# Start-up rework: first batch's row halves and transposes shared among engines, weight waits split, list fill and constant rows rescheduled

A Trainium2 kernel in raw Bass, reviewed for correctness before it was run.

## The reference

~~~python
import numpy as np
import jax
import jax.numpy as jnp
def _softmax(x, axis=-1):
    return jax.nn.softmax(x, axis=axis)
def _gelu(x):
    return jax.nn.gelu(x, approximate=True)
def _silu(x):
    return jax.nn.silu(x)
def _sigmoid(x):
    return jax.nn.sigmoid(x)
def _layernorm(x, axis=-1, eps=1e-05):
    m = jnp.mean(x, axis=axis, keepdims=True)
    v = jnp.var(x, axis=axis, keepdims=True)
    return (x - m) / jnp.sqrt(v + eps)
def _scatter_add(tgt, idx, src, axis=0):
    return tgt.at[idx].add(src)
def _segment_sum(src, seg, n):
    return jax.ops.segment_sum(src, seg, n)
kernel_name = 'mk_prb_d1_jaxref_r4_d2ff12'
def setup_inputs(seed: int=0):
    np.random.seed(seed)
    _w = jnp.asarray
    def _L0_attn_setup():
        import jax, jax.numpy as jnp
        import numpy as np
        B, S, E, H = (2, 512, 256, 16)
        D = E // H
        NEG_INF = -1e+30
        def alibi_slopes(n_head):
            return jnp.asarray([2.0 ** (-8.0 * (i + 1) / n_head) for i in range(n_head)], dtype=jnp.float32)
        key = jax.random.key(seed)
        ks = jax.random.split(key, 5)
        scale = 0.02
        return {'x': jax.random.normal(ks[0], (B, S, E), dtype=jnp.float32), 'W_kqv': jax.random.normal(ks[1], (E, 3 * E), dtype=jnp.float32) * scale, 'b_kqv': jnp.zeros((3 * E,), dtype=jnp.float32), 'W_proj': jax.random.normal(ks[2], (E, E), dtype=jnp.float32) * scale, 'b_proj': jnp.zeros((E,), dtype=jnp.float32), 'slopes': alibi_slopes(H)}
    _L0_attn_in = _L0_attn_setup()
    def _L0_ffn_setup():
        import jax, jax.numpy as jnp
        import numpy as np
        key = jax.random.key(seed)
        k0, k1, k2, k3 = jax.random.split(key, 4)
        B, S, D, F, E = (8, 512, 256, 512, 8)
        x = jax.random.normal(k0, (B, S, D), dtype=jnp.float32)
        Wg = jax.random.normal(k1, (D, E), dtype=jnp.float32) * 0.02
        W1 = jax.random.normal(k2, (E, D, F), dtype=jnp.float32) * 0.02
        W2 = jax.random.normal(k3, (E, F, D), dtype=jnp.float32) * 0.02
        return {'x': x, 'Wg': Wg, 'W1': W1, 'W2': W2}
    _L0_ffn_in = _L0_ffn_setup()
    _d = {'L0_attn_x': _L0_attn_in['x'], 'L0_attn_W_kqv': _L0_attn_in['W_kqv'], 'L0_attn_b_kqv': _L0_attn_in['b_kqv'], 'L0_attn_W_proj': _L0_attn_in['W_proj'], 'L0_attn_b_proj': _L0_attn_in['b_proj'], 'L0_attn_slopes': _L0_attn_in['slopes'], 'L0_ffn_Wg': _L0_ffn_in['Wg'], 'L0_ffn_W1': _L0_ffn_in['W1'], 'L0_ffn_W2': _L0_ffn_in['W2']}
    _x0 = _d['L0_attn_x']
    _d['L0_attn_x'] = jax.random.normal(jax.random.fold_in(jax.random.key(seed), 1), (8, 512, 256), dtype=_x0.dtype)
    del _x0
    return _d
def reference(L0_attn_x, L0_attn_W_kqv, L0_attn_b_kqv, L0_attn_W_proj, L0_attn_b_proj, L0_attn_slopes, L0_ffn_Wg, L0_ffn_W1, L0_ffn_W2):
    def _L0_attn_ref(x, W_kqv, b_kqv, W_proj, b_proj, slopes):
        import jax, jax.numpy as jnp
        import numpy as np
        B, S, E, H = (2, 512, 256, 16)
        D = E // H
        NEG_INF = -1e+30
        def alibi_slopes(n_head):
            return jnp.asarray([2.0 ** (-8.0 * (i + 1) / n_head) for i in range(n_head)], dtype=jnp.float32)
        b, s, e = x.shape
        kqv = x @ W_kqv + b_kqv
        k, q, v = jnp.split(kqv, 3, axis=-1)
        k = k.reshape(b, s, H, D)
        q = q.reshape(b, s, H, D)
        v = v.reshape(b, s, H, D)
        attn = jnp.einsum('bqhd,bkhd->bhqk', q, k) * (1.0 / jnp.sqrt(jnp.float32(D)))
        i = jnp.arange(s)[:, None]
        j = jnp.arange(s)[None, :]
        rel = (j - i).astype(jnp.float32)
        bias = slopes[:, None, None] * jnp.tril(rel)
        bias = jnp.where(j > i, NEG_INF, bias)
        attn = jax.nn.softmax(attn + bias[None], axis=-1)
        y = jnp.einsum('bhqk,bkhd->bqhd', attn, v).reshape(b, s, e)
        return y @ W_proj + b_proj
    def _L0_ffn_ref(x, Wg, W1, W2):
        import jax, jax.numpy as jnp
        import numpy as np
        B, S, D = x.shape
        E = Wg.shape[1]
        T = B * S
        cap = max(1, T // E)
        xt = x.reshape(T, D)
        logits = xt @ Wg
        probs = jax.nn.softmax(logits, axis=-1)
        pT = probs.T
        _, top_idx = jax.lax.top_k(pT, cap)
        sel = jnp.zeros((E, T), dtype=bool).at[jnp.arange(E)[:, None], top_idx].set(True)
        masked = jnp.where(sel, pT, -jnp.inf)
        assigned = sel.any(axis=0)
        tok2exp = jnp.where(assigned, jnp.argmax(masked, axis=0), jnp.argmax(pT, axis=0))
        weights = jnp.take_along_axis(probs, tok2exp[:, None], axis=1)[:, 0]
        out = jnp.zeros_like(xt)
        for e in range(E):
            gate = jnp.where(tok2exp == e, weights, 0.0)
            h = jax.nn.gelu(xt @ W1[e], approximate=False) @ W2[e]
            out = out + gate[:, None] * h
        return out.reshape(B, S, D)
    x = L0_attn_x
    xn = _layernorm(x, axis=-1)
    x = x + _L0_attn_ref(xn, L0_attn_W_kqv, L0_attn_b_kqv, L0_attn_W_proj, L0_attn_b_proj, L0_attn_slopes) + _L0_ffn_ref(xn, L0_ffn_Wg, L0_ffn_W1, L0_ffn_W2)
    return x
_drawn_inputs = setup_inputs
def setup_inputs(seed=0):
    import zlib
    import numpy as np
    out = dict(_drawn_inputs(seed))
    spreads = {'L0_attn_b_kqv': (0.0, 0.278), 'L0_attn_b_proj': (0.0, 0.1)}
    factors = {'L0_ffn_Wg': 4.0, 'L0_ffn_W1': 3.803, 'L0_ffn_W2': 3.721, 'L0_attn_slopes': 2.909}
    for name, (base, spread) in spreads.items():
        noise = np.random.default_rng([zlib.crc32(name.encode()), seed]).standard_normal(out[name].shape)
        drawn = base * np.exp(spread * noise) if base else spread * noise
        out[name] = jnp.asarray(drawn.astype(out[name].dtype))
    for name, factor in factors.items():
        out[name] = (out[name] * factor).astype(out[name].dtype)
    return out
~~~

## The kernel before

This version passed the check below.

Parts that the change does not touch are left out, as marked.

~~~python
from contextlib import ExitStack
import concourse.bass as bass
from concourse import mybir
F32, F16, BF16 = mybir.dt.float32, mybir.dt.float16, mybir.dt.bfloat16
I32, U32 = mybir.dt.int32, mybir.dt.uint32
U8 = mybir.dt.uint8
ALU = mybir.AluOpType
ACT = mybir.ActivationFunctionType
AX = mybir.AxisListType.X
P = 128
B, S, E, H, D = 8, 512, 256, 16, 16
T = B * S
NT = T // P
TB = S // P
EC = E // P
X, FF = 8, 512
FC = FF // P
CAP = T // X
SLOTS = 8
AHEAD = 4
OUT_BANKS = (4, 6, 5, 7)
HID_BANKS = (2, 0)
PAIRS = len(HID_BANKS)
HID = 3
ROWS_FIRST = 3
ROWS_EARLY = 4
TILES = NT + X
WORK = TILES - 1
HG = 4
NG = H // HG
NP = H // 2
WS = 256.0
WQ = 16.0
SCORE = 1.0 / (4.0 * WQ * WQ)
POS = 32.0
SHIFT = 32768.0
NEG = -1e30 / SCORE
FAR_Q = -60000.0
EPS = 1e-5
HALF = 64
R_DATA = 3
BLOCKS = 3
ROWS = BLOCKS * D
R_SHIFT = R_DATA + ROWS
R_FREE = R_SHIFT + 2
QROWS = ROWS + 2
FARS = HALF - R_FREE
FAR = -(-S // (2 * FARS + 1))
MID = 256
VW = D + 1
ROW = 2 * E + 4
BITS = 30
ROUTED = 4
SCATTERS = [(5, 2), (5, 3), (6, 0), (6, 1), (6, 2), (6, 3), (7, 0), (7, 1)]
PER_EXPERT = NT // X
FILLS = 10
TURNED = 6 * NG
HALVES = 3
NO_TOKEN = 1 << 20
UNITS = [((0, 3),), ((1, 3),), ((0, 2), (0, 0)), ((1, 2), (1, 0)), ((0, 1), (1, 1))]
NU = len(UNITS)
PIECES = [(0, (0,)), (1, (0,)), (0, (1, 3)), (1, (1, 3)), (None, (2,))]
PARTS = [(c, j) for c in range(2) for j in range(len(PIECES))]
NSJ = len(PARTS)
SLOTS_ROW = NSJ * NG
LEAD = 10
EARLY_C = {1: 0, 3: 1}
EARLY = len(EARLY_C) + TB
MASKED = 7
V_LAST = SLOTS_ROW * (B - 1)
LAST_BANKS = (4, 5, 0, 1, 2, 3)
STEPS = [(0, u) for u in (1, 8, 15, 22, 29, 36)] + [(n, u) for n in range(1, ROUTED) for u in (2, 8, 14)]
at_slot = lambda n, u: (n + u // SLOTS_ROW, u % SLOTS_ROW // NSJ, u % NSJ)
COUNT_AT = {at_slot(n, u): it for it, (n, u) in enumerate(STEPS)}
TOTAL_AT = {at_slot(n, u + 5): it for it, (n, u) in enumerate(STEPS)}
TAKE_AT = {at_slot(n, u + 6): it for it, (n, u) in enumerate(STEPS)}
assert 2 * len(STEPS) == BITS
UNITS_BY = lambda n, u: min((n * SLOTS_ROW + u + LEAD) // 2, NU * NG * (B - 1))
UNITS_AT = lambda n, u: range(UNITS_BY(n, u) if n + u else 0, UNITS_BY(n, u + 1))
TURN = SLOTS_ROW - LEAD + 1
PROJECT = {(2, 7): 0, (2, 9): 1, (3, 4): 2, (3, 7): 3}
RESIDUAL = {(2, 8): 0, (3, 0): 1, (3, 5): 2, (3, 8): 3}
W_AT = (0, 512, 1024, 896)
W_ALL = 1280
PIECES_AT = {3: (0,), 6: (1, 2, 3)}
PIECES_LAST = {5: (0,), 7: (1, 2, 3)}
NQ = 4
def layer(nc, x, w_kqv, b_kqv, w_proj, b_proj, slopes, wg, w1, w2, out):
    x_t = x.rearrange("b (t p) e -> b p t e", p=P)
    qk_d = [nc.dram_tensor(f"{n}_parts", [B, 2, r, NP * S], F16, kind="Internal").ap() for n, r in (("k", ROWS), ("q", QROWS))]
    xa_d = nc.dram_tensor("x_plus_attention", [T, E], F32, kind="Internal").ap()
    ws_d = nc.dram_tensor("expert_parts", [X, P, 2, 2, 1024], F16, kind="Internal").ap()
    xs_d = nc.dram_tensor("sorted_rows", [TILES * P, ROW], F16, kind="Internal").ap()
# ... lines 94 to 96 left out
    with ExitStack() as ctx:
        sb_at = {}
        def sb(name, shape, dt):
            sb_at[name] = -(-nc.sbuf_base // 32) * 32
            return ctx.enter_context(nc.sbuf_tensor(name, shape, dt))
        def sem(name):
            return ctx.enter_context(nc.semaphore(name))
        def sems(name, n=2):
            return [sem(f"{name}{i}") for i in range(n)]
        ps = ctx.enter_context(nc.psum_tensor("ps", [P, 8, 512], F32))
# ... lines 107 to 171 left out
        K_POS, K_ONES = slice(0, 3), slice(32, 34)
        K_FAR, Q_FAR = slice(64, 64 + 2 * FARS), slice(96, 96 + 2 * FARS)
        wk_f = yn_all[:, :, :].rearrange("p a b -> p (a b)")[:, 0:EC * (3 * E + X)].rearrange("p (k c) -> p k c", k=EC)
        flat = pr_all[:, :, :].rearrange("p a b -> p (a b)")
        at = [0]
        def cut(n_bytes, dt, pattern=None, **dims):
            n = n_bytes // 4
            v = flat[:, at[0]:at[0] + n]
# ... lines 180 to 197 left out
        w2_h = vt[:, 0:4].rearrange("p b t h w -> p (b t h w)").bitcast(F16)[:, 0:X * 1024] \
            .rearrange("p (x w) -> p x w", x=X)
        w2_l = qs[:, 0].rearrange("p a c n -> p (a c n)").rearrange("p (x w) -> p x w", x=X)
        at[0] = 0
        xT = cut(8 * 4 * P * 2, F16, "p (q a c) -> p q a c", q=8, a=4)
        hg = cut(HID * FF * 4, F32, "p (q c) -> p q c", q=HID)
        hh = cut(HID * 2 * FF * 2, F16, "p (q a c) -> p q a c", q=HID, a=2)
        assert at[0] <= 4 * W_ALL
        at[0] = 4 * W_ALL
        xg = cut(8 * E * 4, F32, "p (q c) -> p q c", q=8)
        ob = cut(8 * E * 4, F32, "p (q c) -> p q c", q=8)
        empty = ecmp[:, :, :].rearrange("p a b -> p (a b)").bitcast(F16)[:, 0:ROW]
        const_made = sem("const_made")
        pool_step = sem("pool_step")
        w_in, sl_in, cst_in = sem("w_in"), sem("sl_in"), sem("cst_in")
        dve_step = sem("dve_step")
        act_step = sem("act_step")
        w_split = sem("w_split")
        x_in, x_free = sems("x_in", 3), sem("x_free")
        stats = sem("stats")
        std_made = sem("std_made")
        xn_made, xw_made = sem("xn_made"), sem("xw_made")
        t_made, t_used = sem("t_made"), sem("t_used")
        qk_made, hi_made, lo_made = sem("qk_made"), sem("hi_made"), sem("lo_made")
        parts_out = [sems(f"parts_out{p}_", 4) for p in range(2)]
        v_made, v_used = sem("v_made"), sem("v_used")
        we_in, we_hi, we_lo, we_out = sems("we_in"), sem("we_hi"), sem("we_lo"), sems("we_out")
        sl_made, al_made, rows_in = sem("sl_made"), sem("al_made"), sems("rows_in", 3)
# ... lines 226 to 249 left out
        block = ctx.enter_context(nc.Block())
        def after(eng, signal, value):
            if not isinstance(value, int) or value > 0:
                eng.wait_ge(signal, value)
# ... lines 254 to 260 left out
        def hidden(s):
            b = HID_BANKS[s % PAIRS]
            return ps[:, b:b + 2, :].rearrange("p b (f j n) -> p (b f) j n", f=FC // 2, j=2)
        def halves(st, rows):
            return [st[HALF * e + rows.start:HALF * e + rows.stop] for e in range(2)]
        def high_part(q):
            x_, a_, j = q // 2 % X, q // (2 * X), q % 2
            return w2_h[:, x_, j * 512:(j + 1) * 512] if a_ else wq_part[j][0]
        def shift_half(eng, n, e):
            for r in range(2):
                row = HALF * e + R_SHIFT + r
                eng.dma_start(qs[row:row + 1, n % 2, e].rearrange("p c (t q) -> p (c t) q", q=P),
                              cc[NP * TB * e:NP * TB * (e + 1), r, :]).then_inc(c_in[n % 2], 16)
        @block.sync
        def _(sp):
            sp.dma_start(xin[0], x_t[0]).then_inc(x_in[0], 16)
            sp.dma_start(wk_f[:, :, 0:3 * E], w_kqv.rearrange("(k p) c -> p k c", p=P)).then_inc(w_in, 16)
            sp.dma_start(wk_f[:, :, 3 * E:], wg.rearrange("(k p) c -> p k c", p=P)).then_inc(w_in, 16)
            for c in range(4):
                sp.dma_start(bqk[:, c:c + 1], b_kqv[c * P:(c + 1) * P].rearrange("(h d) -> d h", d=D),
                             allow_slow_non_contiguous=True).then_inc(w_in, 16)
            sp.dma_start(sl[0:3, 0, :], slopes.partition_broadcast(3)).then_inc(sl_in, 16)
            sp.dma_start(wp[:, :, :], w_proj.rearrange("(i p) n -> p i n", p=P)).then_inc(cst_in, 16)
            sp.dma_start(bv[:, :], b_kqv[2 * E:3 * E].rearrange("(i p) -> p i", p=P),
                         allow_slow_non_contiguous=True).then_inc(cst_in, 16)
            sp.dma_start(xb[:, :], b_proj.partition_broadcast(P)).then_inc(cst_in, 16)
            def constant_rows():
                sp.wait_ge(consts, 1)
                sp.wait_ge(zeros, 4)
                def constants(dst, src):
                    n = dst.shape[0]
                    sp.dma_start(dst, c_rows[src][:, None, :].broadcast_to([n, dst.shape[1], S])).then_inc(rows_in[0], 16)
                for e in range(2):
                    r0 = HALF * e
                    far = lambda rows: slice(rows.start + FARS * e, rows.start + FARS * (e + 1))
                    both = lambda rows: ks[rows].rearrange("r p c n -> r (p c) n")
                    constants(both(slice(r0, r0 + 3)), K_POS)
                    constants(both(slice(r0 + R_SHIFT, r0 + R_FREE)), K_ONES)
                    constants(both(slice(r0 + R_FREE, r0 + HALF)), far(K_FAR))
                    constants(qs[r0 + R_FREE:r0 + HALF].rearrange("r p e c n -> r (p e c) n"), far(Q_FAR))
            def alibi_rows():
                sp.wait_ge(al_made, 2)
                for p in range(2):
                    sp.dma_start(qs[HALF:HALF + 3, p, 1], qs[0:3, 1, 0]).then_inc(rows_in[1], 16)
                sp.wait_ge(rows_in[1], 32)
                sp.dma_start(qs[0:3, 1, 0], qs[0:3, 0, 0]).then_inc(rows_in[2], 16)
            def load_group(n, g):
                p, cs = n % 2, slice(2 * g, 2 * g + 2)
                for e in range(2):
                    for dst, src in ((ks[HALF * e + R_DATA:HALF * e + R_SHIFT, p, cs], qk_d[0]),
                                     (qs[HALF * e + R_DATA:HALF * e + R_FREE, p, e, cs], qk_d[1])):
                        v = src[n, g // 2].rearrange("r (c e n) -> r e c n", e=2, n=S)
                        sp.dma_start(dst, v[:, e, 2 * (g % 2):2 * (g % 2) + 2, :]).then_inc(grp_in[p][g], 16)
            def store_parts(n, c):
                sp.wait_ge(lo_made, 4 * n + c + 1)
                both, again = ((0, 2), (1, 0))[c // 2]
                v = qk_d[c // 2][n, c % 2, :, :]
                sp.dma_start(v[both * D:(both + 2) * D].rearrange("(s d) (h n) -> (d h) s n", s=2, n=S),
                             pt[n % 2][c]).then_inc(parts_out[n % 2][c], 16)
                sp.dma_start(v[again * D:(again + 1) * D].rearrange("d (h n) -> (d h) n", n=S),
# ... lines 321 to 323 left out
            for n in range(B):
                if n == 1:
                    sp.wait_ge(const_made, 11)
                    sp.dma_start(qk_d[1][:, :, ROWS:QROWS, :].rearrange("b a r m -> (b a) (r m)"),
                                 empty[0:2 * B, 0:S][:, None, :].broadcast_to([2 * B, 2 * NP, S])).then_inc(zrows_in, 16)
                if n == 2:
                    constant_rows()
                if n == 3:
                    alibi_rows()
                for c in range(4):
                    store_parts(n, c)
                if 3 <= n <= 6:
                    r = (n - 3) // 2
                    sp.wait_ge(zrows_in, 16)
                    for c in range(4):
                        sp.wait_ge(parts_out[r][c], 32)
                    for g in (0, 1) if n % 2 else (2, 3):
                        load_group(r, g)
            for p in range(2):
# ... lines 343 to 345 left out
            def load_quarter(q):
                x_, a_, j = q // 2 % X, q // (2 * X), q % 2
                after(sp, we_lo, q - 1)
                if a_ == 0:
# ... lines 350 to 354 left out
            def store_quarter(q):
                x_, a_, j = q // 2 % X, q // (2 * X), q % 2
                sp.wait_ge(we_lo, q + 1)
                for part in range(a_, 2):
                    sp.dma_start(ws_d[x_, :, part, a_, j * 512:(j + 1) * 512], wq_part[j][part]).then_inc(we_out[j], 16)
            def shift_rows(n):
                sp.wait_ge(c_made, n + 1)
# ... lines 362 to 371 left out
            def store_sum(n):
                sp.wait_ge(xadd_made, TB * (n + 1))
                sp.dma_start(xa_t[n], xr[:, :, :]).then_inc(xa_out, 16)
            sp.wait_ge(v_made, NT)
            for q in range(2):
                load_quarter(q)
# ... lines 378 to 420 left out
            def load_tokens(s, q):
                sp.dma_start(token[:, q, :], xs_words[s * P:(s + 1) * P, E:E + 2]).then_inc(xs_in[q], 16)
            sp.wait_ge(y_made, NG * B - 1)
            for q in range(ROWS_EARLY):
# ... lines 425 to 455 left out
        def _(pool):
# ... lines 457 to 464 left out
            mark(pool.memset(epst[:, :], EPS))
            pool.sem_inc(const_made, 1)
            for m in (id16, idb, idf):
                pool.affine_select(out=m[:, :], in_=m[:, :], compare_op=ALU.not_equal, fill=1.0, base=0,
                                   pattern=[[-1, P]], channel_multiplier=1).then_inc(const_made, 1)
            def halves_of_rows(n):
                pool.wait_ge(xn_made, n + 1)
                v = xnp[:, n * TB:(n + 1) * TB, :]
                mark(pool.tensor_copy(v[:, :, 0:E], xn))
                pool.tensor_tensor(v[:, :, E:2 * E], xn, v[:, :, 0:E], ALU.subtract).then_inc(xw_made, 1)
            for e in range(2):
                pool.memset(qs[:, 1, e].rearrange("r c n -> r (c n)").bitcast(F32), 0.0).then_inc(zeros, 1)
            halves_of_rows(0)
            pool.memset(ones[:, :], 1.0).then_inc(pool_step, 1)
            pool.memset(tri[:, :], 0.0).then_inc(pool_step, 1)
            pool.memset(own[:, :], 1.0).then_inc(pool_step, 1)
            step[0] += 3
            mark(pool.memset(maxmask[:, :], 0.0))
            blocks = own[:, :].rearrange("p (e a) -> p e a", e=X)
# ... lines 484 to 487 left out
            pool.affine_select(out=tri[:, :], in_=tri[:, :], compare_op=ALU.is_ge, fill=-1.0, base=-1,
                               pattern=[[1, P]], channel_multiplier=-1).then_inc(const_made, 1)
            pool.affine_select(out=maxmask[:, :], in_=maxmask[:, :], compare_op=ALU.is_ge, fill=NEG, base=0,
                               pattern=[[-1, P]], channel_multiplier=1).then_inc(const_made, 1)
            pool.memset(seg[:, :, :], 1.0).then_inc(const_made, 1)
            for p in range(2):
                pool.memset(vt[:, 4 * p:4 * p + 4].rearrange("p b t h w -> p (b t h) w")[:, :, D:VW], 1.0).then_inc(const_made, 1)
            pool.memset(empty[:, :], 0.0).then_inc(const_made, 1)
            pool.memset(thr[:, :], 0.0).then_inc(const_made, 1)
            halves_of_rows(1)
            mark(pool.iota(posi[K_POS, :], pattern=[[int(POS), S]], base=-MID * int(POS), channel_multiplier=0))
            mark(pool.tensor_copy(c_rows[K_POS, :], posi[K_POS, :]))
            mark(pool.memset(c_rows[K_ONES, :], SHIFT))
            mark(pool.memset(c_rows[K_FAR, :], SHIFT))
            mark(pool.affine_select(out=c_rows[K_FAR, :], in_=c_rows[K_FAR, :], compare_op=ALU.is_ge, fill=0.0, base=-FAR,
                                    pattern=[[1, S]], channel_multiplier=-FAR))
            mark(pool.memset(c_rows[Q_FAR, :], 0.0))
            mark(pool.affine_select(out=c_rows[Q_FAR, :], in_=c_rows[Q_FAR, :], compare_op=ALU.is_ge, fill=FAR_Q, base=-FAR,
                                    pattern=[[1, S]], channel_multiplier=-FAR))
            pool.sem_inc(consts, 1)
            halves_of_rows(2)
            pool.wait_ge(sl_made, 1)
            for e in range(2):
                mark(pool.tensor_copy(qs[0:3, e, 0], sl[0:3, 6, :].rearrange("p (c e) -> p e c", e=2)[:, e][:, :, None]
                                      .broadcast_to([3, NP, S])))
            pool.sem_inc(al_made, 2)
            halves_of_rows(3)
            base = 11
            def ints(pattern, n, b0, out_ap, chan=0):
                mark(pool.iota(iot[:, 0:n], pattern=pattern, base=b0, channel_multiplier=chan))
                mark(pool.tensor_copy(out_ap, iot[:, 0:n]))
            ints([[-1, X], [0, NT]], X * NT, X, rank8[:, :, :].rearrange("p a b -> p (a b)"))
            ints([[0, X], [P, NT]], X * NT, 0, lim[:, :, :].rearrange("p a b -> p (a b)"))
            ints([[1, TILES], [0, X]], TILES * X, 0, sno[:, :, :].rearrange("p a b -> p (a b)"))
            mark(pool.iota(xnp[:, :, 2 * E:2 * E + 2].bitcast(I32).rearrange("p t a -> p (t a)"), pattern=[[P, NT]], base=0,
                           channel_multiplier=1))
            pool.wait_ge(const_made, base)
            mark(pool.memset(seg[:, :, 0:1], 0.0))
            for k in range(BITS // 2):
                for j in range(3):
                    pool.memset(bits[:, k, j:j + 1], (j + 1) << (BITS - 2 - 2 * k)).then_inc(pool_step, 1)
            step[0] += 3 * BITS // 2
            for k in range(SLOTS):
                pool.memset(place[:, k:k + 1], float(X ** k)).then_inc(pool_step, 1)
            step[0] += SLOTS
            mark(pool.memset(empty[:, 2 * E:2 * E + 2].bitcast(I32), NO_TOKEN))
            pool.sem_inc(consts, 1)
            halves_of_rows(4)
            for n in range(5, B):
                halves_of_rows(n)
            def expert_low(q):
                j = q % 2
                pool.wait_ge(we_hi, q + 1)
                for half in (slice(0, 256), slice(256, 512)):
                    last = pool.tensor_tensor(wq_part[j][1][:, half], wq[j][:, half], high_part(q)[:, half], ALU.subtract)
                last.then_inc(we_lo, 1)
            def normalise(G):
# ... lines 545 to 550 left out
            def add_bias(n):
                if n < B - 1:
                    pool.wait_ge(xr_in, 16 * (n + 1))
                else:
                    pool.wait_ge(x_last_in, 16)
                rows = xr[:, :, :] if n < B - 1 else x_last
                for t in range(TB):
                    last = pool.tensor_tensor(rows[:, t, :], rows[:, t, :], xb[:, :], ALU.add)
                last.then_inc(xr_made, 1)
            def scatter(t):
                pool.indirect_dma_start(out=xs_words, out_offset=bass.IndirectOffsetOnAxis(ap=pos[:, t:t + 1].bitcast(U32), axis=0),
                                        in_=xnp[:, t, :].bitcast(I32), in_offset=None).then_inc(scattered[t // PER_EXPERT], 16)
            pool.wait_ge(bias_made, 1)
            for q in range(NQ):
                expert_low(q)
            def empty_list(part):
                n_ = TILES // FILLS
                pool.dma_start(xs_words.rearrange("(s p) c -> p s c", p=P)[:, part * n_:(part + 1) * n_, :],
                               empty[:, :].bitcast(I32)[:, None, :].broadcast_to([P, n_, ROW // 2])).then_inc(list_init, 16)
            for n in range(B):
                for g in range(NG):
                    G = NG * n + g
                    for c in range(2):
                        pool.wait_ge(exp_made, NSJ * G + (c + 1) * len(PIECES))
                        h0 = HG * (g % 2) + 2 * c
                        for h in (h0, h0 + 1) if n < MASKED else ():
                            c0 = h * W_ALL if h < 7 else h * W_ALL + P - S
                            v = flat[:, c0:c0 + 3 * S].rearrange("p (t q) -> p t q", q=S)
                            v = v[:, :, 0:P] if h < 7 else v[:, :, S - P:S]
                            pool.affine_select(out=v, in_=v, compare_op=ALU.is_ge, fill=0.0, base=0,
                                               pattern=[[0, 3], [1, P]], channel_multiplier=-1).then_inc(sel_made, 1)
# ... lines 582 to 587 left out
                    if 2 <= G < TURNED + 2:
                        normalise(G - 2)
                    if G == TURNED + 2:
                        pool.memset(wp_wide, 0.0).then_inc(wide_zero, 1)
                    if (n, g) == (B - 1, 2):
                        add_bias(B - 1)
                    if NG <= G < NG + FILLS:
                        empty_list(G - NG)
                    if n == 0 and g == 1:
                        pool.wait_ge(xb_made, 1)
                        add_bias(0)
                    elif n > 1 and g == 0:
                        add_bias(n - 1)
                    if (n, g) == SCATTERS[0]:
                        pool.wait_ge(pos_made, 1)
                        pool.wait_ge(list_init, 16 * FILLS)
                    if (n, g) in SCATTERS:
                        for t in range(PER_EXPERT):
# ... lines 606 to 633 left out
        def _(act):
            def root(n):
                act.wait_ge(stats, n + 1)
                act.activation(std[:, :], mv[:, :, 1], ACT.Sqrt, bias=epst[:, 0:1]).then_inc(std_made, 1)
            def take_rows(n):
                act.wait_ge(t_made, n + 1)
                after(act, v_made, 4 * (n - 1))
                for a_ in range(1 if n else 2):
                    act.activation(xt[n % 2][:, a_].rearrange("p k n -> p (k n)"), bank[a_].bitcast(F16),
                                   ACT.Copy).then_inc(t_used, 1)
            for n in (1, 2):
                act.dma_start(xin[n], x_t[n]).then_inc(x_in[n], 16)
            act.wait_ge(const_made, 1)
            act.activation(std[:, 0:1], epst[:, 0:1], ACT.Sqrt, bias=epst[:, 0:1]).then_inc(act_step, 1)
            act.wait_ge(act_step, 1)
            root(0)
            act.wait_ge(w_in, 96)
            for k in range(EC):
                act.activation(w_h[:, k, 0:2 * E].rearrange("p (c d h) -> p c d h", d=D, h=8),
                               wk_f[:, k, 0:2 * E].rearrange("p (c h d) -> p c d h", d=D, h=8),
                               ACT.Copy, scale=WQ).then_inc(w_split, 1)
            act.activation(w_h[:, :, 2 * E:], wk_f[:, :, 2 * E:], ACT.Copy, scale=WS).then_inc(w_split, 1)
            act.activation(bqk[:, :], bqk[:, :], ACT.Copy, scale=WQ).then_inc(act_step, 1)
            act.wait_ge(act_step, 2)
            take_rows(0)
            root(1)
            for n in range(B):
                def hi(c):
                    act.wait_ge(qk_made, 4 * n + c + 1)
                    after(act, parts_out[n % 2][c], 32 * (n // 2))
                    act.activation(pt[n % 2][c][:, 0, :], bank[2 + c], ACT.Identity, bias=bqk[:, c:c + 1]).then_inc(hi_made, 1)
                if n < B - 3:
# ... lines 666 to 673 left out
                for t in range(TB):
                    act.wait_ge(v_made, 4 * n + t + 1)
                    vb = bank[6 + t % 2]
                    act.activation(vt[:, n, t, :, 0:D], vb[:, 0:E].rearrange("p (h d) -> p h d", h=H), ACT.Copy, scale=1.0 / WS)
                    act.activation(lg[:, 4 * n + t, :], vb[:, E:E + X], ACT.Copy, scale=1.0 / WS).then_inc(v_used, 1)
            act.wait_ge(lg_made, 1)
            act.activation(pe8[:, :, :], lg[:, :, :], ACT.Exp).then_inc(exp8, 1)
            def expert_high(q):
# ... lines 682 to 684 left out
                act.activation(high_part(q), wq[j], ACT.Copy, scale=WS)
                act.activation(wq[j], wq[j], ACT.Copy, scale=WS).then_inc(we_hi, 1)
            def copy_y(G):
                act.wait_ge(y_made, G + 1)
                after(act, y_normal, G - 1)
                act.activation(ysb[:, G % 2, :], bank[6], ACT.Copy).then_inc(y_copied, 1)
            for q in range(NQ):
                if q == 2:
# ... lines 693 to 695 left out
            for n in range(B):
                for g in range(NG):
                    G = NG * n + g
# ... lines 699 to 718 left out
            def cross(s):
# ... lines 720 to 722 left out
                act.activation(hg[:, q, :].rearrange("p (f n) -> p f n", f=FC), hidden(s)[:, :, 1, :],
                               ACT.Copy).then_inc(cross_out, 1)
            def gelu(s):
                q = s % HID
                act.wait_ge(h_summed, s + 1)
                act.activation(hg[:, q, :], hg[:, q, :], ACT.Gelu, scale=1.0 / WS).then_inc(hg_made, 1)
            def high(s):
                q = s % HID
                act.wait_ge(hg_made, s + 1)
                after(act, o_made, s - HID + 1)
                act.activation(hh[:, q, 0, :], hg[:, q, :], ACT.Copy).then_inc(hh_made, 1)
            for s in range(WORK):
                cross(s)
# ... lines 736 to 740 left out
        def _(dve):
# ... lines 742 to 755 left out
            def normal_rows(n):
                dve.wait_ge(std_made, n + 1)
                mark(dve.reciprocal(rstd[:, :], std[:, :]))
                after(dve, xw_made, n)
                for t in range(TB):
                    last = dve.tensor_scalar(xn[:, t, :], xin[n % 3][:, t, :], mv[:, t, 0:1], rstd[:, t:t + 1],
                                             ALU.subtract, ALU.mult)
                last.then_inc(xn_made, 1)
                dve.wait_ge(xn_made, n + 1)
                dve.sem_inc(x_free, 1)
            for e in range(2):
                dve.memset(qs[:, 0, e].rearrange("r c n -> r (c n)").bitcast(F32), 0.0).then_inc(zeros, 1)
            measure(0)
            normal_rows(0)
            dve.wait_ge(w_split, 3)
            for k in range(EC):
                for c in range(4):
                    lo, hi = w_l[:, k, c * P:(c + 1) * P], w_h[:, k, c * P:(c + 1) * P]
                    dve.scalar_tensor_tensor(out=lo.rearrange("p (d h) -> p d h", h=8),
                                             in0=wk_f[:, k, c * P:(c + 1) * P].rearrange("p (h d) -> p d h", d=D), scalar=WQ,
                                             in1=hi.rearrange("p (d h) -> p d h", h=8), op0=ALU.mult, op1=ALU.subtract)
            mark(dve.scalar_tensor_tensor(out=w_l[:, :, 2 * E:], in0=wk_f[:, :, 2 * E:], scalar=WS, in1=w_h[:, :, 2 * E:],
                                          op0=ALU.mult, op1=ALU.subtract))
            dve.sem_inc(w_split, 1)
            measure(1)
            def slope_parts():
                al = slice(0, 3)
                dve.wait_ge(sl_in, 16)
                dve.wait_ge(const_made, 4)
                mark(dve.tensor_scalar(sl[al, 1, :], sl[al, 0, :], 1.0 / (SCORE * POS), None, ALU.mult))
                for r in range(3):
                    mark(dve.tensor_copy(slb[al, r, :], sl[al, 1 + r, :]))
                    if r < 2:
                        mark(dve.tensor_tensor(sl[al, 2 + r, :], sl[al, 1 + r, :], slb[al, r, :], ALU.subtract))
                mark(dve.tensor_scalar(sl[al, 4, :], slb[al, 0, :], idf[al, 0:1], None, ALU.mult))
                for r in (1, 2):
                    mark(dve.scalar_tensor_tensor(out=sl[al, 4 + r, :], in0=slb[al, r, :], scalar=idf[al, r:r + 1],
# ... lines 793 to 808 left out
            for n in range(B):
# ... lines 810 to 813 left out
                for c in range(4):
                    dve.wait_ge(hi_made, 4 * n + c + 1)
                    dve.scalar_tensor_tensor(out=pt[n % 2][c][:, 1, :], in0=bank[2 + c], scalar=bqk[:, c:c + 1],
                                             in1=pt[n % 2][c][:, 0, :], op0=ALU.add, op1=ALU.subtract).then_inc(lo_made, 1)
                    if n == B - 1 and c in EARLY_C:
                        row_max(0, EARLY_C[c] // NU, EARLY_C[c] % NU)
                if n < B - 1:
                    dve.wait_ge(t_made, n + 2)
                    after(dve, v_made, 4 * n)
                    dve.tensor_copy(xt[(n + 1) % 2][:, 1].rearrange("p k n -> p (k n)"), bank[1].bitcast(F16)).then_inc(t_used, 1)
                if n == 0:
                    slope_parts()
            for u in range(len(EARLY_C), EARLY):
                row_max(0, u // NU, u % NU)
            dve.wait_ge(v_used, NT)
            dve.wait_ge(consts, 2)
            bc = lambda ap: ap[:, :, None].broadcast_to([P, NT, X])
            mark(dve.tensor_reduce(r32[:, 0, :], lg[:, :, :], AX, ALU.max))
            mark(dve.tensor_tensor(lg[:, :, :], lg[:, :, :], bc(r32[:, 0, :]), ALU.subtract))
            dve.sem_inc(lg_made, 1)
            dve.memset(bank[6], 0.0).then_inc(y_zero, 1)
            dve.wait_ge(bias_made, 1)
            dve.tensor_tensor(xb[:, :], bank[7][:, 0:E], xb[:, :], ALU.add).then_inc(xb_made, 1)
            def make_shift(n1):
# ... lines 838 to 842 left out
                dve.scalar_tensor_tensor(out=cc[:, 1, :], in0=v, scalar=-1.0 / SHIFT, in1=cc[:, 0, :],
                                         op0=ALU.mult, op1=ALU.subtract).then_inc(c_made, 1)
            def invert(G):
                dve.wait_ge(y_copied, G + 1)
# ... lines 847 to 892 left out
            TT = lambda *a, **k: mark(dve.tensor_tensor(*a, **k))
# ... lines 894 to 949 left out
            def list_experts():
                dve.wait_ge(list_init, 16 * FILLS)
                TT(ecmp[:, :, :], r8[:, 4, :][:, None, :].broadcast_to([P, TILES, X]), sno[:, :, :], ALU.is_le)
                mark(dve.tensor_reduce(eidf[:, :], ecmp[:, :, :], AX, ALU.add))
# ... lines 954 to 960 left out
            R = ROUTED
# ... lines 962 to 988 left out
            def low(s):
                q = s % HID
                dve.wait_ge(hh_made, s + 1)
                dve.tensor_tensor(hh[:, q, 1, :], hg[:, q, :], hh[:, q, 0, :], ALU.subtract).then_inc(hl_made, 1)
            def combine(s, k, q):
                dve.wait_ge(o_made, s + 1)
# ... lines 995 to 1018 left out
        def _(pe):
            pe.wait_ge(const_made, 4)
            def six(out, lhs, rhs):
                terms = [(0, 0), (0, 1), (1, 0)]
# ... lines 1023 to 1027 left out
            def turn_rows(n):
                pe.wait_ge(xw_made, n + 1)
                after(pe, t_used, 2 * n)
                for t in range(TB):
                    for a_ in range(2):
                        for k in range(EC):
                            last = pe.transpose(bank[a_].bitcast(F16)[:, k * S + t * P:k * S + (t + 1) * P],
                                                xnp[:, n * TB + t, (a_ * EC + k) * P:(a_ * EC + k + 1) * P], id16[:, :])
                last.then_inc(t_made, 1)
            turn_rows(0)
            pe.wait_ge(w_split, 4)
            def max_unit(n1, g, k):
                u = NU * (NG * n1 + g) + k
# ... lines 1041 to 1056 left out
            def early_unit(u):
                if u == 0:
# ... lines 1059 to 1061 left out
                    pe.wait_ge(rows_in[2], 16)
                    pe.wait_ge(const_made, 11)
                if u == 1:
                    pe.wait_ge(lo_made, 4 * (B - 1) + 2)
                max_unit(0, u // NU, u % NU)
            W = (w_h, w_l)
            for n in range(B):
                pe.wait_ge(t_used, 2 * n + 2)
                xt_n = xt[n % 2]
                for c in range(4):
                    after(pe, lo_made, 4 * (n - 1) + c + 1)
                    six(bank[2 + c], lambda a_, k: W[a_][:, k, c * P:(c + 1) * P],
                        lambda b_, k: xt_n[:, b_, k, :]).then_inc(qk_made, 1)
                    if n == B - 1 and c in EARLY_C:
                        early_unit(EARLY_C[c])
                if n < B - 1:
                    turn_rows(n + 1)
                for t in range(TB):
                    after(pe, v_used, 4 * n + t - 1)
                    six(bank[6 + t % 2][:, 0:E + X], lambda a_, k: xt_n[:, a_, k, t * P:(t + 1) * P],
                        lambda b_, k: W[b_][:, k, 2 * E:3 * E + X]).then_inc(v_made, 1)
                    if n == B - 1:
                        early_unit(len(EARLY_C) + t)
            pe.wait_ge(lo_made, 4 * B)
            pe.wait_ge(v_used, NT)
            pe.wait_ge(cst_in, 48)
            for i in range(2):
                last = pe.matmul(bank[7][:, 0:E], bv[:, i:i + 1].broadcast_to([P, P]), wp[:, i, :], start=(i == 0), stop=(i == 1))
# ... lines 1090 to 1134 left out
            def turn_max(n1):
                pe.wait_ge(max_made, NU * NG * (n1 + 1))
                pe.transpose(bank[7][0:HALF, 256:256 + P], mx[:, n1 % 2].rearrange("p e c t -> p (e c t)"),
                             idf[:, :]).then_inc(ct_made, 1)
            def project(n, t, halves_, dst, begin=True):
                for i in halves_:
                    for g in (2 * i, 2 * i + 1):
# ... lines 1142 to 1146 left out
            def total(it):
                pe.wait_ge(cnt_made, it + 1)
                pe.matmul(bank[7][:, 384:387], own[:, :], cnt1[:, :], start=True, stop=True).then_inc(tot_made, 1)
            def over_limit():
                pe.wait_ge(cnt_made, BITS // 2 + 1)
                pe.matmul(bank[7][:, 384:384 + X], ones[:, :], cnt[:, :], start=True, stop=True).then_inc(tot_made, 1)
            def turn_chances():
                pe.wait_ge(pr_made, 1)
# ... lines 1155 to 1158 left out
            def turn_limits():
                pe.wait_ge(thr_made, 1)
                pe.transpose(bank[7][:, 0:P], thr[:, 0:1].broadcast_to([P, P]), idf[:, :]).then_inc(prt_made, 1)
            for u in range(EARLY, NG * NU):
                max_unit(0, u // NU, u % NU)
# ... lines 1164 to 1174 left out
            for n in range(B):
                for g in range(NG):
                    G = NG * n + g
# ... lines 1178 to 1294 left out
_INS = ['L0_attn_x', 'L0_attn_W_kqv', 'L0_attn_b_kqv', 'L0_attn_W_proj', 'L0_attn_b_proj', 'L0_attn_slopes',
        'L0_ffn_Wg', 'L0_ffn_W1', 'L0_ffn_W2']
def kernel(**inputs):
# ... lines 1298 to 1303 left out
    for name in _INS:
        a = _np.ascontiguousarray(inputs[name])
        arrays[f"in_{name}_dram"] = a
        args.append(nc.dram_tensor(f"in_{name}_dram", a.shape, _mybir.dt.from_np(a.dtype), kind="ExternalInput").ap())
    args.append(nc.dram_tensor("out_0_dram", (B, S, E), _mybir.dt.float32, kind="ExternalOutput").ap())
# ... lines 1309 to 1312 left out
~~~

## The change

The change shortens the start of the kernel. ScalarE and VectorE make batch 0's fp16 high and low rows in place of GpSimd. VectorE takes the low half of the first transpose, and weight splitting starts as soon as the weights themselves have landed, with the bias loads counted apart. The fill of the sorted-row list moves to the start of GpSimd's program, and the constant and slope rows are cut into smaller pieces so that they delay the row stores and row halves less.

~~~diff
--- before.py
+++ after.py
@@ -208,9 +208,10 @@
         ob = cut(8 * E * 4, F32, "p (q c) -> p q c", q=8)
         empty = ecmp[:, :, :].rearrange("p a b -> p (a b)").bitcast(F16)[:, 0:ROW]
         const_made = sem("const_made")
         pool_step = sem("pool_step")
-        w_in, sl_in, cst_in = sem("w_in"), sem("sl_in"), sem("cst_in")
+        w_in, b_in, sl_in, cst_in = sem("w_in"), sem("b_in"), sem("sl_in"), sem("cst_in")
+        x0_high = sem("x0_high")
         dve_step = sem("dve_step")
         act_step = sem("act_step")
         w_split = sem("w_split")
         x_in, x_free = sems("x_in", 3), sem("x_free")
@@ -277,30 +278,29 @@
             sp.dma_start(wk_f[:, :, 0:3 * E], w_kqv.rearrange("(k p) c -> p k c", p=P)).then_inc(w_in, 16)
             sp.dma_start(wk_f[:, :, 3 * E:], wg.rearrange("(k p) c -> p k c", p=P)).then_inc(w_in, 16)
             for c in range(4):
                 sp.dma_start(bqk[:, c:c + 1], b_kqv[c * P:(c + 1) * P].rearrange("(h d) -> d h", d=D),
-                             allow_slow_non_contiguous=True).then_inc(w_in, 16)
+                             allow_slow_non_contiguous=True).then_inc(b_in, 16)
             sp.dma_start(sl[0:3, 0, :], slopes.partition_broadcast(3)).then_inc(sl_in, 16)
             sp.dma_start(wp[:, :, :], w_proj.rearrange("(i p) n -> p i n", p=P)).then_inc(cst_in, 16)
             sp.dma_start(bv[:, :], b_kqv[2 * E:3 * E].rearrange("(i p) -> p i", p=P),
                          allow_slow_non_contiguous=True).then_inc(cst_in, 16)
             sp.dma_start(xb[:, :], b_proj.partition_broadcast(P)).then_inc(cst_in, 16)
-            def constant_rows():
+            def constant_rows(e):
                 sp.wait_ge(consts, 1)
                 sp.wait_ge(zeros, 4)
                 def constants(dst, src):
                     n = dst.shape[0]
                     sp.dma_start(dst, c_rows[src][:, None, :].broadcast_to([n, dst.shape[1], S])).then_inc(rows_in[0], 16)
-                for e in range(2):
-                    r0 = HALF * e
-                    far = lambda rows: slice(rows.start + FARS * e, rows.start + FARS * (e + 1))
-                    both = lambda rows: ks[rows].rearrange("r p c n -> r (p c) n")
-                    constants(both(slice(r0, r0 + 3)), K_POS)
-                    constants(both(slice(r0 + R_SHIFT, r0 + R_FREE)), K_ONES)
-                    constants(both(slice(r0 + R_FREE, r0 + HALF)), far(K_FAR))
-                    constants(qs[r0 + R_FREE:r0 + HALF].rearrange("r p e c n -> r (p e c) n"), far(Q_FAR))
+                r0 = HALF * e
+                far = lambda rows: slice(rows.start + FARS * e, rows.start + FARS * (e + 1))
+                both = lambda rows: ks[rows].rearrange("r p c n -> r (p c) n")
+                constants(both(slice(r0, r0 + 3)), K_POS)
+                constants(both(slice(r0 + R_SHIFT, r0 + R_FREE)), K_ONES)
+                constants(both(slice(r0 + R_FREE, r0 + HALF)), far(K_FAR))
+                constants(qs[r0 + R_FREE:r0 + HALF].rearrange("r p e c n -> r (p e c) n"), far(Q_FAR))
             def alibi_rows():
-                sp.wait_ge(al_made, 2)
+                sp.wait_ge(al_made, NP)
                 for p in range(2):
                     sp.dma_start(qs[HALF:HALF + 3, p, 1], qs[0:3, 1, 0]).then_inc(rows_in[1], 16)
                 sp.wait_ge(rows_in[1], 32)
                 sp.dma_start(qs[0:3, 1, 0], qs[0:3, 0, 0]).then_inc(rows_in[2], 16)
@@ -326,13 +326,15 @@
                     sp.wait_ge(const_made, 11)
                     sp.dma_start(qk_d[1][:, :, ROWS:QROWS, :].rearrange("b a r m -> (b a) (r m)"),
                                  empty[0:2 * B, 0:S][:, None, :].broadcast_to([2 * B, 2 * NP, S])).then_inc(zrows_in, 16)
                 if n == 2:
-                    constant_rows()
-                if n == 3:
+                    constant_rows(0)
+                if n == 4:
                     alibi_rows()
                 for c in range(4):
                     store_parts(n, c)
+                if n == 2:
+                    constant_rows(1)
                 if 3 <= n <= 6:
                     r = (n - 3) // 2
                     sp.wait_ge(zrows_in, 16)
                     for c in range(4):
@@ -473,9 +475,8 @@
                 mark(pool.tensor_copy(v[:, :, 0:E], xn))
                 pool.tensor_tensor(v[:, :, E:2 * E], xn, v[:, :, 0:E], ALU.subtract).then_inc(xw_made, 1)
             for e in range(2):
                 pool.memset(qs[:, 1, e].rearrange("r c n -> r (c n)").bitcast(F32), 0.0).then_inc(zeros, 1)
-            halves_of_rows(0)
             pool.memset(ones[:, :], 1.0).then_inc(pool_step, 1)
             pool.memset(tri[:, :], 0.0).then_inc(pool_step, 1)
             pool.memset(own[:, :], 1.0).then_inc(pool_step, 1)
             step[0] += 3
@@ -491,10 +492,19 @@
                                pattern=[[-1, P]], channel_multiplier=1).then_inc(const_made, 1)
             pool.memset(seg[:, :, :], 1.0).then_inc(const_made, 1)
             for p in range(2):
                 pool.memset(vt[:, 4 * p:4 * p + 4].rearrange("p b t h w -> p (b t h) w")[:, :, D:VW], 1.0).then_inc(const_made, 1)
-            pool.memset(empty[:, :], 0.0).then_inc(const_made, 1)
+            mark(pool.memset(empty[:, :], 0.0))
+            mark(pool.memset(empty[:, 2 * E:2 * E + 2].bitcast(I32), NO_TOKEN))
+            pool.sem_inc(const_made, 1)
             pool.memset(thr[:, :], 0.0).then_inc(const_made, 1)
+            def empty_list(part):
+                n_ = TILES // FILLS
+                pool.dma_start(xs_words.rearrange("(s p) c -> p s c", p=P)[:, part * n_:(part + 1) * n_, :],
+                               empty[:, :].bitcast(I32)[:, None, :].broadcast_to([P, n_, ROW // 2])).then_inc(list_init, 16)
+            pool.wait_ge(cst_in, 48)
+            for part in range(FILLS):
+                empty_list(part)
             halves_of_rows(1)
             mark(pool.iota(posi[K_POS, :], pattern=[[int(POS), S]], base=-MID * int(POS), channel_multiplier=0))
             mark(pool.tensor_copy(c_rows[K_POS, :], posi[K_POS, :]))
             mark(pool.memset(c_rows[K_ONES, :], SHIFT))
@@ -506,13 +516,15 @@
                                     pattern=[[1, S]], channel_multiplier=-FAR))
             pool.sem_inc(consts, 1)
             halves_of_rows(2)
             pool.wait_ge(sl_made, 1)
-            for e in range(2):
-                mark(pool.tensor_copy(qs[0:3, e, 0], sl[0:3, 6, :].rearrange("p (c e) -> p e c", e=2)[:, e][:, :, None]
-                                      .broadcast_to([3, NP, S])))
-            pool.sem_inc(al_made, 2)
+            def slope_rows(e):
+                for c in range(0, NP, 2):
+                    pool.tensor_copy(qs[0:3, e, 0, c:c + 2], sl[0:3, 6, :].rearrange("p (c e) -> p e c", e=2)[:, e, c:c + 2, None]
+                                     .broadcast_to([3, 2, S])).then_inc(al_made, 1)
+            slope_rows(0)
             halves_of_rows(3)
+            slope_rows(1)
             base = 11
             def ints(pattern, n, b0, out_ap, chan=0):
                 mark(pool.iota(iot[:, 0:n], pattern=pattern, base=b0, channel_multiplier=chan))
                 mark(pool.tensor_copy(out_ap, iot[:, 0:n]))
@@ -529,9 +541,8 @@
             step[0] += 3 * BITS // 2
             for k in range(SLOTS):
                 pool.memset(place[:, k:k + 1], float(X ** k)).then_inc(pool_step, 1)
             step[0] += SLOTS
-            mark(pool.memset(empty[:, 2 * E:2 * E + 2].bitcast(I32), NO_TOKEN))
             pool.sem_inc(consts, 1)
             halves_of_rows(4)
             for n in range(5, B):
                 halves_of_rows(n)
@@ -562,12 +573,8 @@
                                         in_=xnp[:, t, :].bitcast(I32), in_offset=None).then_inc(scattered[t // PER_EXPERT], 16)
             pool.wait_ge(bias_made, 1)
             for q in range(NQ):
                 expert_low(q)
-            def empty_list(part):
-                n_ = TILES // FILLS
-                pool.dma_start(xs_words.rearrange("(s p) c -> p s c", p=P)[:, part * n_:(part + 1) * n_, :],
-                               empty[:, :].bitcast(I32)[:, None, :].broadcast_to([P, n_, ROW // 2])).then_inc(list_init, 16)
             for n in range(B):
                 for g in range(NG):
                     G = NG * n + g
                     for c in range(2):
@@ -590,10 +597,8 @@
                     if G == TURNED + 2:
                         pool.memset(wp_wide, 0.0).then_inc(wide_zero, 1)
                     if (n, g) == (B - 1, 2):
                         add_bias(B - 1)
-                    if NG <= G < NG + FILLS:
-                        empty_list(G - NG)
                     if n == 0 and g == 1:
                         pool.wait_ge(xb_made, 1)
                         add_bias(0)
                     elif n > 1 and g == 0:
@@ -637,23 +642,24 @@
                 act.activation(std[:, :], mv[:, :, 1], ACT.Sqrt, bias=epst[:, 0:1]).then_inc(std_made, 1)
             def take_rows(n):
                 act.wait_ge(t_made, n + 1)
                 after(act, v_made, 4 * (n - 1))
-                for a_ in range(1 if n else 2):
-                    act.activation(xt[n % 2][:, a_].rearrange("p k n -> p (k n)"), bank[a_].bitcast(F16),
-                                   ACT.Copy).then_inc(t_used, 1)
+                act.activation(xt[n % 2][:, 0].rearrange("p k n -> p (k n)"), bank[0].bitcast(F16), ACT.Copy).then_inc(t_used, 1)
             for n in (1, 2):
                 act.dma_start(xin[n], x_t[n]).then_inc(x_in[n], 16)
             act.wait_ge(const_made, 1)
             act.activation(std[:, 0:1], epst[:, 0:1], ACT.Sqrt, bias=epst[:, 0:1]).then_inc(act_step, 1)
             act.wait_ge(act_step, 1)
             root(0)
-            act.wait_ge(w_in, 96)
+            act.wait_ge(xn_made, 1)
+            act.activation(xnp[:, 0:TB, 0:E], xn, ACT.Copy).then_inc(x0_high, 1)
+            act.wait_ge(w_in, 32)
             for k in range(EC):
                 act.activation(w_h[:, k, 0:2 * E].rearrange("p (c d h) -> p c d h", d=D, h=8),
                                wk_f[:, k, 0:2 * E].rearrange("p (c h d) -> p c d h", d=D, h=8),
                                ACT.Copy, scale=WQ).then_inc(w_split, 1)
             act.activation(w_h[:, :, 2 * E:], wk_f[:, :, 2 * E:], ACT.Copy, scale=WS).then_inc(w_split, 1)
+            act.wait_ge(b_in, 64)
             act.activation(bqk[:, :], bqk[:, :], ACT.Copy, scale=WQ).then_inc(act_step, 1)
             act.wait_ge(act_step, 2)
             take_rows(0)
             root(1)
@@ -766,18 +772,26 @@
             for e in range(2):
                 dve.memset(qs[:, 0, e].rearrange("r c n -> r (c n)").bitcast(F32), 0.0).then_inc(zeros, 1)
             measure(0)
             normal_rows(0)
-            dve.wait_ge(w_split, 3)
+            dve.wait_ge(x0_high, 1)
+            dve.tensor_tensor(xnp[:, 0:TB, E:2 * E], xn, xnp[:, 0:TB, 0:E], ALU.subtract).then_inc(xw_made, 1)
             for k in range(EC):
+                dve.wait_ge(w_split, k + 1)
                 for c in range(4):
                     lo, hi = w_l[:, k, c * P:(c + 1) * P], w_h[:, k, c * P:(c + 1) * P]
                     dve.scalar_tensor_tensor(out=lo.rearrange("p (d h) -> p d h", h=8),
                                              in0=wk_f[:, k, c * P:(c + 1) * P].rearrange("p (h d) -> p d h", d=D), scalar=WQ,
                                              in1=hi.rearrange("p (d h) -> p d h", h=8), op0=ALU.mult, op1=ALU.subtract)
+            dve.wait_ge(w_split, 3)
             mark(dve.scalar_tensor_tensor(out=w_l[:, :, 2 * E:], in0=wk_f[:, :, 2 * E:], scalar=WS, in1=w_h[:, :, 2 * E:],
                                           op0=ALU.mult, op1=ALU.subtract))
             dve.sem_inc(w_split, 1)
+            def take_low(n):
+                dve.wait_ge(t_made, n + 1)
+                after(dve, v_made, 4 * (n - 1))
+                dve.tensor_copy(xt[n % 2][:, 1].rearrange("p k n -> p (k n)"), bank[1].bitcast(F16)).then_inc(t_used, 1)
+            take_low(0)
             measure(1)
             def slope_parts():
                 al = slice(0, 3)
                 dve.wait_ge(sl_in, 16)
@@ -817,11 +831,9 @@
                                              in1=pt[n % 2][c][:, 0, :], op0=ALU.add, op1=ALU.subtract).then_inc(lo_made, 1)
                     if n == B - 1 and c in EARLY_C:
                         row_max(0, EARLY_C[c] // NU, EARLY_C[c] % NU)
                 if n < B - 1:
-                    dve.wait_ge(t_made, n + 2)
-                    after(dve, v_made, 4 * n)
-                    dve.tensor_copy(xt[(n + 1) % 2][:, 1].rearrange("p k n -> p (k n)"), bank[1].bitcast(F16)).then_inc(t_used, 1)
+                    take_low(n + 1)
                 if n == 0:
                     slope_parts()
             for u in range(len(EARLY_C), EARLY):
                 row_max(0, u // NU, u % NU)
~~~

## The check

The check is the build for the chip, then a run in the instruction-level simulator with its race detector on. The run must end, and the outputs must be finite and agree with the reference within bounds. The ways it can end:

A. it passes
B. a data race: two accesses to the same memory (SBUF, PSUM or DRAM) that nothing orders, a PSUM bank conflict among them
C. a semaphore race: a wait that different increments can meet, or an increment or clear that is not ordered with a wait and can change what the wait sees
D. deadlock or hang: instructions wait on each other for ever, whether the build finds the cycle, the simulator stops, or the run times out
E. NaN or inf turns up in an output or on the way
F. wrong values: finite, but they differ from the reference by more than the check allows
G. a read of memory that was never written or still holds another tile's data, or an access out of bounds
H. the build refuses the kernel: no space, an operand or instruction that the hardware rules do not allow, or a check of the builder such as low-precision accumulation
I. the chip stops the program with an error

## The review, before the run

**Batch 0 halves (`xn`, `xnp`).** VectorE writes `xn` and raises `xn_made`. ScalarE runs `act.wait_ge(xn_made, 1)`, writes the high half and raises `x0_high`. VectorE waits for that, writes the low half and raises `xw_made`. PE's `turn_rows(0)` waits for `xw_made` 1, so it is ordered behind both writers.

`normal_rows(1)` overwrites `xn` only after `after(dve, xw_made, n)` with n = 1. That covers VectorE's read directly and ScalarE's read through `x0_high`. GpSimd's scatter much later waits for `pos_made`, which follows VectorE's wait on `x0_high`.

**`xw_made` has two producers.** VectorE gives the first count and GpSimd gives counts 2 to 8. GpSimd's first increment needs `xn_made` 2. VectorE raises that only after its own wait for `xw_made` 1. No wait can be met by the wrong increment.

**`t_used`.** ScalarE now gives one count per batch in `take_rows`, and `take_low(n)` gives the other. PE waits for `2 * n + 2`, and turning batch n+1 needs `2 * (n + 1)`. The next batch's copies need the next `t_made`, so neither engine can run ahead. ScalarE reads bank 0 and VectorE reads bank 1. `take_low(n + 1)` expands to the waits it replaces, `t_made` n+2 and `v_made` 4n.

**Cycle check at the start.** VectorE blocks in `take_low(0)` on `t_made` 1. PE needs only `const_made` 4 and `xw_made` 1 for that, and both are raised earlier. PE's `w_split` 4 is raised before `take_low(0)`. ScalarE's `root(1)` needs `measure(1)`, which follows, and nothing ahead of it needs `root(1)`.

**Weights.** `w_in` now counts two DMAs, 32, and `b_in` counts four, 64. Both waits ask for the full count. VectorE's `dve.wait_ge(w_split, k + 1)` covers exactly `w_h[:, k, 0:2 * E]`. The wait for 3 precedes use of the value columns. `bqk` is rescaled only after `b_in` 64.

**`empty` and the list.** Both memsets are marked, so GpSimd waits for them before `sem_inc(const_made, 1)` and before the fills. `const_made` still reaches 11: 1 + 3 + 1 + 1 + 1 + 2 + 1 + 1.

NO_TOKEN now sits in `empty` before the zero-row DMA, which reads columns 0 to S = 512. The token starts at 2E = 512, so it is not read there. Ten fills of four tiles cover all 40 tiles at disjoint addresses. The scatter and `list_experts` still wait for 160, and `ecmp` overwrites `empty` only after that. `cst_in` comes from DMAs that SP issues without any wait. The ten fills need about 5120 descriptors per side, well within the ring area that the Trainium skill's DMA page describes.

**Constant and slope rows.** `constant_rows(0)` and `(1)` together still issue eight DMAs. `slope_rows` gives 4 + 4 = 8 = NP counts, and `alibi_rows` waits for NP. Destination `qs[0:3, e, 0, c:c + 2]` is [3, 2, S] and matches the broadcast source.

SP at n = 4 waits for GpSimd past `halves_of_rows(3)`. That needs `xn_made` 4, which depends on no row stores. ScalarE at batch 4 needs the stores of batches 0 and 2, which SP has already issued. The moved rows touch partitions 0:3 and 53:64 of each half, while `load_group` writes 3:53. PE uses them first in batch 7.

**Numerics.** The high half is still an fp16 rounding of the same fp32 value, and the low half is the remainder. Only the engines differ.

**Least trusted place.** `[:, e, c:c + 2, None]` mixes an integer and `None` in one index, where the old code used two. The shape works out if the builder indexes as numpy does. The second is any omitted line that still waits on `w_in` at 96, but of the shown readers of `wk_f`, ScalarE's wait for `w_in` 32 and VectorE's all go through `w_split`.

Chances: A 87%, B 3%, C 2%, D 3%, E 0.5%, F 1.5%, G 1%, H 1.5%, I 0.5%.

Forecast: A

## The result

The version passed the check. It also gave the right result on a Trainium2 chip.

## Which parts matter

Each of these was run through the same check:

- the change without its part at lines 477 to 515 (from `halves_of_rows(0)`) of the kernel before: failed with a data race ("RaceCondition: Single-core race (core 0) / WRITE(xnp) without proper synchronization with prior op WRITE(xnp) which is Activation instruction #5, but this WRITE is only synchronized with Activation instructions through #4. / Prior Instruction I-2064 : ACT Activation wait:S[xn_made]>=1 out=[dt.float16@xnp_set:[[16512, 128], [516, 4], [1, 256]]] in=[dt.float32@pr_all_set+3072:[[10240, 128], [1, 1024]], 0, 1, 0] func=ActivationFunctionType.Copy  update:S[x0_high]++1")
- the change without its part at lines 770 to 823 (from `dve.wait_ge(w_split, 3)`) of the kernel before: deadlocked ("DeadlockException: Deadlock detected! / simulate(): machine quiescent with 48 timeline(s) still parked — deadlock: /   core 0 I-1000: parked on DeviceAcquire { device: Engine { engine: Pool, component: WAIT_STAGE }, role: OTHER, parts: DeviceParts { mask: 65535, mode: 0 } }")

## Why

The version passes because each job moved to another engine took its semaphore counts with it. Two runs with a part left out test the most tightly coupled piece, batch 0's row halves.

**Who writes batch 0's halves.** ScalarE now writes the high half behind `act.wait_ge(xn_made, 1)`. VectorE writes the low half behind `dve.wait_ge(x0_high, 1)` and raises `xw_made`. GpSimd's `halves_of_rows(0)` has to go, because it waits only for `xn_made` 1 and nothing orders it against ScalarE.

The run without the GpSimd part, which keeps that call, fails with a data race. The prior write is ScalarE's activation into `xnp`, with pattern `[516, 4], [1, 256]`: four tiles of 256 columns, the high half. The tool does not name the second writer. GpSimd's `tensor_copy` is the one that fits, since VectorE's write there is to other columns and waits for `x0_high`.

**Who raises `xw_made` first.** The run without the VectorE part deadlocks, and the code order gives a cycle:
- `normal_rows(0)` raises `xn_made` to 1.
- GpSimd's first remaining call is `halves_of_rows(1)`, which waits for `xn_made` 2 before it raises `xw_made`.
- VectorE raises `xn_made` to 2 only in `normal_rows(1)`, after `after(dve, xw_made, n)` with n = 1. The place of that call is among the lines left out.

GpSimd would then wait for VectorE, VectorE in `normal_rows(1)` for ScalarE's `std_made` 2, ScalarE in `take_rows(0)` for PE's `t_made` 1, and PE in `turn_rows(0)` for `xw_made` 1, which only GpSimd is left to raise. The printed message counts 48 parked timelines and shows one of them, I-1000, parked on acquiring GpSimd's wait stage. It does not name the waits, so this cycle is an inference. That version would also be one `t_used` short, because ScalarE gives one count for batch 0 and PE waits for 2.

In the full change VectorE raises `xw_made` to 1 before `normal_rows(1)`, so the chain has a start. GpSimd's first count comes only after `xn_made` 2, so it cannot stand in for VectorE's.

**`t_used`.** `take_rows(n)` and `take_low(n)` give one count each per batch, and PE waits for `2 * n + 2`. Keeping ScalarE's second copy as well would give three counts for batch 0. Batch 1's wait for 4 could then pass with one of its two copies done (not run).

**Weights and biases.** Two DMAs raise `w_in` to 32 and four raise `b_in` to 64, and both waits ask for the whole. Waiting for 32 on the old shared semaphore could have been met by bias loads (not run). Keeping the wait at 96 would never be met (not run).

**`w_split`.** ScalarE gives counts 1 to 3. VectorE adds the fourth only after its own wait for 3, so PE's wait for 4 still means both parts are made.

**The list fill.** The NO_TOKEN memset moved ahead of the fills together with them. Moving only the fills would have let them read `empty` before the token was in it, with no wait shown between their reads and the later memset (not run). GpSimd still waits for `16 * FILLS` before the first scatter, and `list_experts` waits for it before it writes `ecmp`, which shares memory with `empty`.

**Slope rows.** Eight copies raise `al_made` once each, and `sp.wait_ge(al_made, NP)` asks for 8. The old wait for 2 could have released the DMAs while rows were still being written (not run).

The runs do not isolate single lines within a part. They do not show whether moving `alibi_rows` to n == 4 was needed, nor that the start became faster.

## On a chip

A simulator pass leaves open what the chip does with the early DMAs issued from GpSimd while VectorE is busy; the Trainium skill's SBUF page says a VectorE operation in a 2-port mode holds off GpSimd's descriptor writing, as a delay and not an error. The reported chip run gave the right result, which settles correctness for that run. No timing is shown.

## The review in hindsight

The forecast was right. The deciding steps were the paragraph on `xw_made` having two producers and the cycle check at the start. The first found that GpSimd's count needs `xn_made` 2, which VectorE withholds until `xw_made` 1. The run without the VectorE part, which holds VectorE's count, deadlocks, and that fits this chain.

The review treated the removal of `halves_of_rows(0)` as a change of producer, which was right for this version. It did not discuss that leaving the call in would put two unordered writers on the same columns of `xnp`, which is the likely reading of the race report.

One statement was firmer than its support: "Both memsets are marked, so GpSimd waits for them" depends on `mark`, whose definition is in lines left out. The use of `mark` before `sem_inc` elsewhere makes it likely, and nothing failed there. The doubt about the index `[:, e, c:c + 2, None]` is closed by the pass. The review's row ranges were also off: `constant_rows` writes rows 0:3 and 51:64 of each half of `ks`, where `load_group` writes 3:51, and rows 53:64 of `qs`, where it writes 3:53. The rows are still disjoint.

## What to carry to other kernels

When the first trip of a job moves to another engine, check both sides: the old engine must stop doing that trip, and the new engine must raise every count the old one raised that a remaining wait still needs. Here the old writer left in place gave a data race, and the new producer left out gave a deadlock. For a semaphore with two producers, where a wait is meant for one producer's count, check that the other cannot raise a count that meets it first. Where a wait asks for the sum, as on `t_used`, check that neither producer can run a round ahead.
